# A change to a kernel

A Trainium2 kernel in raw Bass. Each change is traced through the code before it is run; then its result is given, and at the end why.

## The inputs

The reference program's inputs, by name, type and shape:

~~~text
x: float32 [16, 256, 256]
ctx_768: float32 [16, 256, 192]
g_xattn: float32 [1]
g_ffn: float32 [1]
L0_xattn_Wv: float32 [128, 256]
L0_xattn_bv: float32 [128]
L0_xattn_Wt: float32 [128, 192]
L0_xattn_bt: float32 [128]
L0_ffn_router_w: float32 [256, 16]
L0_ffn_expert_bias: float32 [16]
L0_ffn_shared_w1: float32 [1, 256, 1024]
L0_ffn_shared_w2: float32 [1, 256, 1024]
L0_ffn_shared_w3: float32 [1, 1024, 256]
L0_ffn_routed_w1: float32 [16, 256, 256]
L0_ffn_routed_w2: float32 [16, 256, 256]
L0_ffn_routed_w3: float32 [16, 256, 256]
~~~

## The kernel

This version passes the check below. Parts that the changes do not touch are left out, as marked.

~~~python
import concourse.bass as bass
from concourse import mybir
from contextlib import ExitStack
P = 128
def flamingo_block(nc, x, x_t, ctx_t, g_xattn, g_ffn, wv_t, bv, wt_t, bt, router_w, expert_bias,
                   shared_w1, shared_w2, shared_w3, routed_w1, routed_w2, routed_w3, out):
    F32, F16, I32, U32 = mybir.dt.float32, mybir.dt.float16, mybir.dt.int32, mybir.dt.uint32
    ALU = mybir.AluOpType
    ACT = mybir.ActivationFunctionType
    AX = mybir.AxisListType
    ds = bass.ds
    B, S, D = x.shape
    TOK = B * S
    NT = TOK // P
    CW = 512
    TPC = CW // P
    NC = TOK // CW
    KD = D // P
# ... lines 19 to 21 left out
    E = router_w.shape[1]
    SH = shared_w1.shape[2]
    J = SH // P
    RH = routed_w1.shape[2]
    PARTS = 2
    PR = P // PARTS
    NRUN = -(-((2 * TOK + E * (PR - 1)) // PR) // PARTS)
    NRUN += NRUN % 2
    NBLK = -(-NRUN // 8) * 8
    NW = NBLK // 4
    NH = PARTS * NRUN
    NRING = 4
    WE = 2 * KD * RH + (RH // P) * D
    WH = WE // 2
    W3E = 2 * KD * RH
    WSH = 2 * KD * SH + J * D
    W3S = 2 * KD * SH
    WSCALE = 64.0
    LN_EPS = 1e-5
    INV_EPS = 1e8
# ... lines 42 to 48 stand in the diff
    ctx = ExitStack()
    with ctx:
        def sb(name, shape, dt):
            return ctx.enter_context(nc.sbuf_tensor(name, shape, dt))
        def sem(name):
            return ctx.enter_context(nc.semaphore(name))
        X = sb("X", [P, NT, D], F32)
        WR = sb("WR", [P, E * 2 * WE], F16)
        WS = sb("WS", [P, 2, WSH], F16)
        XTC = sb("XTC", [P, 2, 2, KD, CW], F16)
        GS = sb("GS", [P, 2, 2, CW], F16)
        SIL = sb("SIL", [P, 2, CW], F32)
# ... lines 61 to 67 stand in the diff
        LOWS = ROWS16[:, 0:NRING * 4 * PR].rearrange("p (g i n) -> p g i n", g=NRING, i=4)
        HIGHS = ROWS16[:, NRING * 4 * PR:NRING * 4 * (PR + NH)].rearrange("p (g i n) -> p g i n", g=NRING, i=4)
        TABLE = ROWS[:, 4, 0:NH]
        XTB = sb("XTB", [P, 4, 2, KD, P], F16)
        GT = sb("GT", [P, 2, 2, RH // P, P], F16)
        ident = sb("ident", [P, P], F32)
        before = sb("before", [P, P], F32)
        ones = sb("ones", [P, P], F32)
        wv = sb("wv", [P, KD, H], F32)
        wt_all = sb("wt", [P, 2, H], F32)
        wt = wt_all[0:KT]
        rw = sb("rw", [P, KD, 2 * E], F32)
        LTS = sb("LTS", [P, P], F32)
# ... lines 81 to 102 left out
        row64 = sb("row64", [P, PR], F16)
        half64 = sb("half64", [P, NH], F16)
        lowf = sb("lowf", [P, 2, NT], F32)
        highf = sb("highf", [P, 2, NT], F32)
        blk_word = sb("blk_word", [1, PARTS * NW], I32)
        row_iota = sb("row_iota", [P, PARTS], F32)
        pack = sb("pack", [P, NW], F32)
# ... lines 110 to 123 left out
        TT = arena([TOK])
        SQT = arena([2, CW])
        XT01 = arena([2 * KD, CW])
        VT = arena([CW])
        SQV = arena([CW])
        M = arena([TPC, D])
        SLOT = 2 * WE
        arena_at[0] = E * SLOT - 2 * 2 * TOK
        CTX_FROM = -(-arena_at[0] // SLOT)
        CTX = arena([2, TOK])
        rows_f = ROWS[:, :, :].rearrange("p a b -> p (a b)").rearrange("p (s k n) -> p s k n", s=2, k=KD)
        XT = [XT01[:, 0:KD, :], XT01[:, KD:2 * KD, :], rows_f[:, 0], rows_f[:, 1], SIL[:, :, :], G[:, :, :]]
        SDROW = GS[:, :, :, :].rearrange("p a b n -> p (a b n)").bitcast(F32)
        BVR = GT[:, :, :, :, :].rearrange("p a b k n -> p (a b k n)").bitcast(F32)[:, 0:H]
        BV4 = XTB[:, 0:2, :, :, :].rearrange("p a b k n -> p (a b k n)").bitcast(F32).rearrange("p (i h) -> p i h", i=TPC)
        stage_f = STAGE[:, :, :].rearrange("p a b -> p (a b)")
        XL2 = stage_f[:, 0:TPC * D].rearrange("p (a b) -> p a b", a=TPC)
        X2T = stage_f[:, TPC * D:TPC * D + KD * CW].rearrange("p (a b) -> p a b", a=KD)
        XHL = stage_f[:, TPC * D + KD * CW:TPC * D + 2 * KD * CW].bitcast(F16)\
            .rearrange("p (a k n) -> p a k n", a=2, k=KD)
        stage_h = stage_f.bitcast(F16)
# ... lines 145 to 164 left out
        CUT_ORDER = [(e - 1, raw_slot(e)) for e in range(CTX_FROM, E)] + [(E - 1, STAGE[:, 0, :])]
        EARLY = len(CUT_ORDER) - 1
        CUT_ORDER += [(e - 1, raw_slot(e)) for e in range(UNDER + 1, CTX_FROM - 1)] + [(CTX_FROM - 2, STAGE[:, 1, :])]
        LATE = len(CUT_ORDER)
# ... lines 169 to 176 left out
        bf = sb("bf", [P, E], F32)
        ea = sb("ea", [P, E], F32)
        base_row = sb("base_row", [P, E], F32)
        lowi = sb("lowi", [P, 2, NT], I32)
        ended = sb("ended", [P, PARTS, E], F32)
        bef = sb("bef", [P, PARTS], F32)
# ... lines 183 to 189 stand in the diff
                 (wv[:, :, :].rearrange("p k h -> p (k h)").bitcast(F16),
                  wt_all[:, :, :].rearrange("p k h -> p (k h)").bitcast(F16)))
        ld_text = sem("ld_text")
        ld_small = sem("ld_small")
        ld_ctx = [sem(f"ld_ctx{i}") for i in range(5)]
        ld_x = [sem(f"ld_x{i}") for i in range(4)]
# ... lines 196 to 200 left out
        c_table = sem("c_table")
# ... lines 202 to 220 left out
        ld_xt = [sem(f"ld_xt{c}") for c in range(NC)]
        s1 = sem("s1")
        v_mm = sem("v_mm")
# ... lines 224 to 238 left out
        xl2 = sem("xl2")
        t2 = sem("t2")
        x2f = sem("x2f")
        x2t = sem("x2t")
        hl2 = sem("hl2")
        r_mm = sem("r_mm")
# ... lines 245 to 250 stand in the diff
        r = sem("r")
        ohs_ready = sem("ohs_ready")
        rank = sem("rank")
        compared = sem("compared")
        summed = sem("summed")
        folding = sem("folding")
        folded = sem("folded")
        idx_ok = sem("idx_ok")
        routed_ok = sem("routed_ok")
        pad_zero = sem("pad_zero")
        ld_xtc = [sem(f"ld_xtc{i}") for i in range(2)]
        s_h = sem("s_h")
# ... lines 263 to 266 left out
        s_y = sem("s_y")
        s_glo0 = sem("s_glo0")
        s_base = sem("s_base")
        products = sem("products")
        bef_ready = sem("bef_ready")
        word_mm = sem("word_mm")
        ld_raw = [sem(f"ld_raw{i}") for i in range(E)]
        w_hi = sem("w_hi")
        w_lo = sem("w_lo")
# ... lines 276 to 284 stand in the diff
        b_tg = sem("b_tg")
        b_ghi = sem("b_ghi")
        b_glo = sem("b_glo")
        b_y = sem("b_y")
        b_yev = sem("b_yev")
        st_y = [sem(f"st_y{i}") for i in range(4)]
# ... lines 291 to 294 left out
        NWP = NC - 2
        WP = WSH // NWP
        assert NWP * WP == WSH
        LAST = NC - 1
        HW = CW // 2
        NORM_TILES = ((0, NT // 4), (NT // 4, NT))
        NCA = NC // 2
        NSA = NCA * J
        POOL_FROM, POOL_TO = 2, J + 2
# ... lines 304 to 316 stand in the diff
            e = (w >> (4 * (b % 4 + 2))) & (E - 1)
            return WR[:, :].rearrange("p (e h n) -> p e h n", e=E, h=2)[:, ds(e, 1), :, :]\
                .rearrange("p a h n -> p (a h) n")
        block = ctx.enter_context(nc.Block())
        @block.sync
        def _(sp):
# ... lines 323 to 325 left out
            def load_xt(c):
                sp.dma_start(XT[c % 6], xt_k[:, :, c * CW:(c + 1) * CW]).then_inc(ld_xt[c], 16)
            ctx_k = ctx_t.rearrange("(k p) n -> p k n", p=KT)
            pieces = (0, CW, 2 * CW, 4 * CW, 6 * CW, TOK)
# ... lines 330 to 354 left out
            for w, at in ((shared_w1, 0), (shared_w2, KD * SH)):
                sp.dma_start(SHST[:, at:at + KD * SH].rearrange("p (k n) -> p k n", k=KD),
                             w[0].rearrange("(k p) n -> p k n", p=P)).then_inc(ld_shared, 16)
            sp.dma_start(SHST[:, W3S:WSH].rearrange("p (j n) -> p j n", j=J),
# ... lines 359 to 361 left out
            def load_raw(m):
                e, raw = CUT_ORDER[m]
                at = raw[:, 0:W3E].rearrange("p (k w n) -> p k w n", k=KD, w=2)
                for w, a in enumerate((routed_w1, routed_w2)):
                    sp.dma_start(at[:, :, w, :], a[e:e + 1, :, :].rearrange("e (k p) n -> p (e k) n", p=P))\
                        .then_inc(ld_raw[m], 16)
                sp.dma_start(raw[:, W3E:WE].rearrange("p (k n) -> p k n", n=D),
# ... lines 369 to 376 stand in the diff
                sp.wait_ge(v_mm, c - 5)
                load_xt(c)
            sp.wait_ge(t_mm, NC)
            for c in range(NC):
                store_chunk(c)
                if c < EARLY:
                    load_raw(c)
                else:
                    sp.wait_ge(st_xt, 2 * 16)
                    u = c - EARLY
# ... lines 387 to 415 stand in the diff
                sp.dma_start(out_tiles[:, ds(c * TPC, TPC), :], X[:, ds(c * TPC, TPC), :]).then_inc(st_out, 16)
            for h in range(2):
                sp.wait_ge(s_base, based(LAST) + h)
                t = LAST * TPC + 2 * h
                sp.dma_start(out_tiles[:, t:t + 2, :], X[:, t:t + 2, :]).then_inc(st_out, 16)
            sp.wait_ge(st_out, (NC + 1) * 16)
            for u in range(4):
                sp.wait_ge(st_y[u], blocks_in_slot(u) * 16)
        @block.gpsimd
        def _(pool):
            pool.memset(rw[:, :, :], 0.0).then_inc(rw_pad, 1)
            pool.memset(ident[:, :], 0.0).then_inc(c_mem, 1)
# ... lines 428 to 430 left out
            pool.iota(tokid[:, :], pattern=[[P, NT]], base=-(TOK // 2), channel_multiplier=1,
# ... lines 432 to 437 left out
            pool.affine_select(out=ident[:, :], in_=ident[:, :], compare_op=ALU.not_equal, fill=1.0,
# ... lines 439 to 444 left out
            for k in range(6):
                pool.wait_ge(c_mem, 3 + k)
                pool.affine_select(out=pack[:, :], in_=pack[:, :], compare_op=ALU.not_equal, fill=float(E ** k),
                                   base=2 - k, pattern=[[-4, NW]], channel_multiplier=1).then_inc(c_mem, 1)
            pool.memset(SDROW, 0.0).then_inc(sdrow_zero, 1)
            pool.wait_ge(ld_small, NSMALL)
            pool.tensor_tensor(BV4, ident[:, 0:TPC].unsqueeze(2).to_broadcast([P, TPC, H]),
                               BVR.unsqueeze(1).to_broadcast([P, TPC, H]), ALU.mult).then_inc(bv4_ready, 1)
            def cut(c):
                pool.wait_ge(x2t, c * 2 + 2)
                pool.sem_inc(pool_apart, 1)
                pool.tensor_tensor(XHL[:, 1], X2T, XHL[:, 0], ALU.subtract).then_inc(hl2, 1)
            with pool.Fori(0, NC) as c:
                cut(c)
            for n in range(POOL_FROM, POOL_TO):
                pool.wait_ge(s_ghi, n + 1)
                hi, lo = GATED[n % 3]
                pool.tensor_tensor(lo, G[:, n % 2, :], hi, ALU.subtract).then_inc(s_glo0, 1)
                if n == 6:
                    pool.wait_ge(ohs_ready, 1)
                    pool.tensor_tensor(SEL, OH[0], SCS, ALU.mult)
                    pool.tensor_tensor(RE, OH[1], SCS, ALU.mult).then_inc(products, 1)
            pool.wait_ge(idx_ok, 1)
            pool.wait_ge(st_rows, NC * 16)
# ... lines 469 to 482 stand in the diff
                if t >= 4:
                    pool.wait_ge(cmb, 2 * (t - 3))
                for k in range(2):
                    pool.indirect_dma_start(out=YG[:, u, k, :], out_offset=None, in_=yrow,
                                            in_offset=bass.IndirectOffsetOnAxis(
                                                ap=posi[:, k, t:t + 1].bitcast(U32), axis=0))\
# ... lines 489 to 492 left out
        def _(act):
            act.preload_act_table(ACT.Sqrt)
            act.wait_ge(ld_text, 32)
            def text(c):
                u = c % 2
                act.wait_ge(t_mm, c + 1)
                act.activation(TT[:, c * CW:(c + 1) * CW], bank[u][:, :], ACT.Identity, bias=btc[:, :])
# ... lines 500 to 506 left out
            def deviation_rows(i):
                act.wait_ge(sd_t, i + 1)
                for b, at, n in (((3, 0, 2 * P),), ((3, 2 * P, 2 * P), (4, 4 * P, 4 * P)))[i]:
                    last = act.activation(SDROW[0:TPC, at:at + n], bank[b][0:TPC, at % CW:at % CW + n], ACT.Copy)
                last.then_inc(sdrow_ready, 1)
            def lead_v(c, first=False):
                act.wait_ge(v_mm, c + 1)
# ... lines 514 to 518 left out
                act.activation(VT, bank[5][:, :], ACT.Copy, scale=tg[:, 0:1]).then_inc(v_sq, 1)
# ... lines 520 to 524 left out
            def scales(c, first=False):
                act.wait_ge(rv_ready, c + 1)
                act.wait_ge(rb, c + 1)
                for u in range(2):
                    if not first:
                        act.wait_ge(added, c * 2 + (u - 1))
                    for i in range(2):
                        last = act.activation(M[:, 2 * u + i, :], bank[6][:, u * D:(u + 1) * D], ACT.Copy,
                                              scale=rv[:, 2 * u + i:2 * u + i + 1])
                    last.then_inc(m_ready, 1)
            def lag(c, first=False):
                for u in range(2):
# ... lines 537 to 541 left out
                    half = bank[3 + u][:, :].rearrange("p (k n) -> p k n", k=KD)
                    act.activation(X2T[:, :, u * D:(u + 1) * D], half, ACT.Copy).then_inc(x2f, 1)
                    act.activation(XHL[:, 0, :, u * D:(u + 1) * D], half, ACT.Copy).then_inc(x2t, 1)
            def logits(c, at, first=False):
# ... lines 546 to 548 left out
                act.activation(LTS[:, :], at, ACT.Copy).then_inc(lt_out, 1)
            def weights_hi(c):
                act.activation(WS[:, 0, ds(c * WP, WP)], SHST[:, ds(c * WP, WP)], ACT.Copy, scale=WSCALE)\
# ... lines 552 to 567 left out
            act.wait_ge(t_norm, NC)
# ... lines 569 to 584 left out
            with act.Fori(2, LAST) as c:
# ... lines 586 to 592 left out
            scales(LAST)
            lag(LAST - 1)
            def silu(n, j, first=False):
                a = j % 2
                act.wait_ge(s_h, n + 1)
# ... lines 598 to 600 left out
            def hidden_hi(n, j):
                a = j % 2
                act.wait_ge(s_g, n + 1)
                if n >= 3:
                    act.wait_ge(s_y, n - 2)
                act.activation(GATED[n % 3][0], G[:, a, :], ACT.Copy).then_inc(s_ghi, 1)
            def routed_hi(m, h):
# ... lines 608 to 612 left out
                act.activation(WR[:, e * SLOT + h * WH:e * SLOT + (h + 1) * WH], raw[:, h * WH:(h + 1) * WH],
                               ACT.Copy, scale=WSCALE).then_inc(w_hi, 1)
# ... lines 615 to 617 left out
            deviation(LAST)
            act.preload_act_table(ACT.Silu)
            logits(LAST - 1, bank[6][:, 0:P])
# ... lines 621 to 623 left out
            lag(LAST)
            silu(2, 2)
            logits(LAST, bank[6][:, P:2 * P])
# ... lines 627 to 630 left out
            act.wait_ge(r_mm, NC)
# ... lines 632 to 634 left out
            for n in range(4, NSE):
                silu(n, n % J)
                hidden_hi(n, n % J)
                for p in range(half, half + CUTS[n]):
                    if p == 2 * LATE:
                        act.wait_ge(routed_ok, 1)
                    routed_hi(p // 2, p % 2)
                half += CUTS[n]
                if n % J == J - 1:
# ... lines 644 to 655 stand in the diff
                    act.wait_ge(b_g, b - 1)
                act.activation(SIL[:, u, 0:RH], bank[u][:, 0:RH], ACT.Silu, scale=1.0 / WSCALE).then_inc(b_sil, 1)
            def g_hi(b, u, first=False):
                act.wait_ge(b_tg, b + 1)
                if not first:
# ... lines 661 to 694 stand in the diff
            for h in range(2):
                part = slice(h * HW, (h + 1) * HW)
                act.activation(SIL[:, a, part], HIDDEN[a][0][:, part], ACT.Silu, scale=1.0 / WSCALE).then_inc(s_sil, 1)
            act.wait_ge(s_y, n - 2)
            for h in range(2):
                part = slice(h * HW, (h + 1) * HW)
                act.wait_ge(s_g, n + 1 + h)
                act.activation(GATED[n % 3][0][:, part], G[:, a, part], ACT.Copy).then_inc(s_ghi, 1)
        @block.vector
        def _(dve):
# ... lines 705 to 714 left out
            def variances(i):
                tiles = slice(*NORM_TILES[i])
                dve.tensor_tensor(gsum[:, tiles], st[:, tiles, 1], st[:, tiles, 4], ALU.subtract)
                link1(dve.tensor_tensor(var1[:, tiles], st[:, tiles, 2], st[:, tiles, 5], ALU.add))
                dve.tensor_scalar(gsum[:, tiles], gsum[:, tiles], 0.5, None, ALU.mult)
                link1(dve.tensor_scalar(var1[:, tiles], var1[:, tiles], 1.0 / D, LN_EPS, ALU.mult, ALU.add))
# ... lines 721 to 735 left out
            def attend(c):
                for u in range(2):
                    dve.wait_ge(dot, c * 2 + (u + 1))
                    dve.wait_ge(m_ready, c * 2 + (u + 1))
                    for i in range(2):
                        last = dve.scalar_tensor_tensor(out=M[:, 2 * u + i, :], in0=M[:, 2 * u + i, :],
                                                        scalar=clip1[:, ds(c * TPC + (2 * u + i), 1)],
                                                        in1=bank[u][:, i * D:(i + 1) * D],
                                                        op0=ALU.min, op1=ALU.mult)
                    last.then_inc(cos_done, 1)
            def add_attention(c):
                for u in range(2):
                    dve.wait_ge(cos_done, c * 2 + (u + 1))
                    xs = X[:, ds(c * TPC + 2 * u, 2), :]
                    dve.tensor_tensor(xs, xs, M[:, 2 * u:2 * u + 2, :], ALU.add).then_inc(added, 1)
            def statistics2(c):
                for u in range(2):
                    dve.wait_ge(added, c * 2 + (u + 1))
                    dve.sem_inc(dve_apart, 1)
                    for i in range(2):
                        last = dve.bn_stats(st2[:, 2 * u + i, :],
                                            X[:, ds(c * TPC + (2 * u + i), 1), :].rearrange("p a n -> p (a n)"))
# ... lines 758 to 761 left out
                for i in range(TPC):
                    last = dve.bn_aggr(mv2[:, i, :], st2[:, i, :])
                last.then_inc(s2_aggr, 1)
            def normalise2(c, first=False):
                dve.wait_ge(sd2_ready, c + 1)
                dve.reciprocal(rs2[:, :], sd2[:, :]).then_inc(s2_rs, 1)
# ... lines 768 to 774 stand in the diff
                                             mv2[:, k, 0:1], rs2[:, k:k + 1], ALU.subtract, ALU.mult)
                last.then_inc(xl2, 1)
            def weights_lo(c):
                dve.wait_ge(ws_hi, c + 1)
                dve.scalar_tensor_tensor(out=WS[:, 1, ds(c * WP, WP)], in0=SHST[:, ds(c * WP, WP)], scalar=WSCALE,
                                         in1=WS[:, 0, ds(c * WP, WP)], op0=ALU.mult, op1=ALU.subtract)\
# ... lines 781 to 786 left out
            for k in range(KD):
                last = dve.scalar_tensor_tensor(out=wv[:, k, :], in0=bank[6][:, 0:H], scalar=-1.0 / D, in1=wv[:, k, :],
# ... lines 789 to 813 left out
            with dve.Fori(2, LAST) as c:
# ... lines 815 to 862 left out
            def sum_experts():
# ... lines 864 to 868 left out
                link(dve.tensor_tensor(base_row[:, :], ea[:, :], bf[:, :], ALU.subtract))
# ... lines 870 to 875 left out
            def table_slots():
# ... lines 877 to 879 left out
                link(dve.tensor_tensor(highf[:, :, :], POSF, lowf[:, :, :], ALU.subtract))
# ... lines 881 to 894 left out
            def indices():
                dve.wait_ge(folded, 1)
                dve.tensor_scalar(idx[:, 0:NRUN], bank[7][:, NH:NH + NRUN], float(TOK // 2), None, ALU.add)\
                    .then_inc(idx_ok, 1)
            def block_experts():
                for s in range(PARTS):
                    last = dve.tensor_scalar(ended[:, s, :], ea[:, :], row_iota[:, s:s + 1], None, ALU.is_le)
                link(last)
                link(dve.tensor_reduce(bef[:, :], ended[:, :, :], AX.X, ALU.add))
                dve.tensor_scalar(bef[:, :], bef[:, :], float(E - 1), None, ALU.min).then_inc(bef_ready, 1)
# ... lines 905 to 912 stand in the diff
                    xs = X[:, ds(c * TPC + k, 1), :].rearrange("p a n -> p (a n)")
                    last = dve.scalar_tensor_tensor(out=xs, in0=SHARED_ROWS[k // 2][:, (k % 2) * D:(k % 2 + 1) * D],
                                                    scalar=tgs[:, :], in1=xs, op0=ALU.mult, op1=ALU.add)
                last.then_inc(s_base, 1)
            def add_routed(t, slot, count, chunks):
                dve.wait_ge(yg[slot], count)
                dve.wait_ge(s_base, chunks)
                xs = X[:, ds(t, 1), :].rearrange("p a n -> p (a n)")
                for k in range(2):
                    if k == 1:
                        dve.wait_ge(cmb, t * 2 + 1)
                    dve.scalar_tensor_tensor(out=xs, in0=YG[:, slot, k, :], scalar=gate[:, k, ds(t, 1)],
# ... lines 925 to 936 left out
            def hidden_lo(n, j):
# ... lines 938 to 940 left out
                dve.tensor_tensor(lo, G[:, a, :], hi, ALU.subtract).then_inc(s_glo, 1)
            def routed_lo(m, h):
# ... lines 943 to 947 left out
                dve.scalar_tensor_tensor(out=WR[:, at + WE:at + WE + WH], in0=raw[:, h * WH:(h + 1) * WH],
                                         scalar=WSCALE, in1=WR[:, at:at + WH], op0=ALU.mult, op1=ALU.subtract)\
                    .then_inc(w_lo, 1)
            attend(LAST)
            add_attention(LAST)
            statistics2(LAST)
            gate_hidden(0, 0, True)
            deviations2(LAST)
            normalise2(LAST)
# ... lines 957 to 981 left out
            add_shared(0)
# ... lines 983 to 993 left out
            for n in range(J + 5, NSE):
                gate_hidden(n, n % J, pool=n - 1 - POOL_FROM if n - 2 < POOL_TO else None)
                if n == J + 6:
                    block_words()
                if n % J == 1:
                    add_shared(n // J - 1)
                if n < FIRST_GROUP + NG:
                    compare(n - FIRST_GROUP)
                if n == FIRST_GROUP + NG + 1:
                    table()
                if n == FIRST_GROUP + NG + 2:
                    indices()
                if n >= POOL_TO:
                    hidden_lo(n, n % J)
# ... lines 1008 to 1017 stand in the diff
                    dve.wait_ge(b_tg, b - 1)
                dve.scalar_tensor_tensor(out=G[:, u, 0:RH], in0=bank[u][:, RH:2 * RH], scalar=1.0 / WSCALE,
                                         in1=SIL[:, u, 0:RH], op0=ALU.mult, op1=ALU.mult).then_inc(b_g, 1)
            def g_lo(b, u):
                dve.wait_ge(b_ghi, b + 1)
                dve.tensor_tensor(GT[:, u, 1], GB[u][:, 0:RH].rearrange("p (k n) -> p k n", k=RH // P),
                                  GT[:, u, 0], ALU.subtract).then_inc(b_glo, 1)
            def rows(b):
                u = b % 4
                dve.wait_ge(b_y, b + 1)
                if b >= 4:
                    dve.wait_ge(st_y[u], b // 4 * 16)
                dve.tensor_copy(YS[:, u, :], YB[b % 2][:, 0:D]).then_inc(b_yev, 1)
            def odd_first(b, w, first=False):
                if not first:
                    dve.wait_ge(b_h, b - 1)
# ... lines 1034 to 1044 stand in the diff
                        w = dve.value_load(blk_word[0:1, ds(NW + (b + 2) // 4, 1)])
                    odd_first(b + 2, w)
                gated(b, 0, b == 0)
# ... lines 1048 to 1064 stand in the diff
            hidden_lo(NSE, NSE % J)
            rows(NRUN - 1)
# ... lines 1067 to 1073 stand in the diff
                    add_routed(t, t % 4, (t // 4 + 1) * 32, based((n - 1) // J - 1))
                done += TILES.get(n, 0)
            n, a = NC * J - 1, (J - 1) % 2
            dve.wait_ge(s_ghi, n - 1)
            for h in range(2):
                part = slice(h * HW, (h + 1) * HW)
# ... lines 1080 to 1082 left out
            for h in range(2):
# ... lines 1084 to 1086 left out
                dve.tensor_tensor(lo[:, part], G[:, a, part], hi[:, part], ALU.subtract).then_inc(s_glo, 1)
            dve.wait_ge(cmb, 2 * NT)
            for h in range(2):
                dve.wait_ge(s_y, n + 1 + h)
                for k in (2 * h, 2 * h + 1):
                    xs = X[:, LAST * TPC + k, :]
                    last = dve.scalar_tensor_tensor(out=xs, in0=SHARED_ROWS[h][:, (k % 2) * D:(k % 2 + 1) * D],
# ... lines 1094 to 1096 left out
        def _(pe):
# ... lines 1098 to 1107 left out
            def text(c):
# ... lines 1109 to 1113 left out
                for k in range(2):
                    last = pe.matmul(bank[u][:, :], wt[:, k, :], CTX[0:KT, k, c * CW:(c + 1) * CW],
# ... lines 1116 to 1119 left out
            def column_sums():
                for k in range(KD):
                    last = pe.matmul(bank[6][:, 0:H], ones[:, :], wv[:, k, :], start=(k == 0), stop=(k == KD - 1))
                last.then_inc(cs_mm, 1)
            def deviation_rows(i):
                pe.wait_ge(sd1_ready, i + 1)
                for c in ((0, 1), range(2, NC))[i]:
                    last = pe.transpose(bank[3 + c // 4][0:TPC, c % 4 * P:(c % 4 + 1) * P],
                                        tmp1[:, c * TPC:(c + 1) * TPC], ident[:, :])
                last.then_inc(sd_t, 1)
            def values(c, first=False):
# ... lines 1131 to 1136 left out
                for k in range(KD):
# ... lines 1138 to 1143 left out
                last.then_inc(v_mm, 1)
            def row_norms(c, first=False):
# ... lines 1146 to 1149 left out
                for i in range(TPC):
                    last = pe.matmul(bank[6][:, i * P:(i + 1) * P], rt[:, ds(c * TPC + i, 1)].to_broadcast([P, P]),
                                     ident[:, :], start=True, stop=True)
# ... lines 1153 to 1160 left out
            def dots(c, first=False, logits=None):
                pe.wait_ge(v_sq, c + 1)
                for u in range(2):
# ... lines 1164 to 1167 left out
                    for i in range(2):
                        last = pe.matmul(bank[u][:, i * D:(i + 1) * D], VT[:, (2 * u + i) * P:(2 * u + i + 1) * P],
                                         TT[:, ds(c * CW + u * S, S)], start=True, stop=True)
                    last.then_inc(dot, 1)
            def transpose2(c):
                pe.wait_ge(xl2, c + 1)
                for u in range(2):
# ... lines 1175 to 1178 left out
                    for k in range(KD):
                        for i in range(2):
                            last = pe.transpose(bank[3 + u][:, k * D + i * P:k * D + (i + 1) * P],
                                                XL2[:, 2 * u + i, k * P:(k + 1) * P], ident[:, :])
                    last.then_inc(t2, 1)
            def router(c, at):
# ... lines 1185 to 1187 left out
                for k in range(KD):
                    for i in range(TPC):
                        last = pe.matmul(at[32 * i:32 * i + 32, :], rw[:, k, :], X2T[:, k, i * P:(i + 1) * P],
                                         start=(k == 0), stop=(k == KD - 1), tile_position=(0, 32 * i))
                last.then_inc(lt_mm, 1)
            def router_rows(c):
                pe.wait_ge(lt_out, c + 1)
                pe.matmul(bank[7][:, ds(c * (TPC * E), TPC * E)], LTS[:, :],
                          ident[:, :].rearrange("p (i s) -> p i s", s=32)[:, :, 0:E],
# ... lines 1197 to 1209 left out
            t_norms(LAST)
# ... lines 1211 to 1224 left out
            for c in range(2, LAST):
# ... lines 1226 to 1233 left out
            dots(LAST, logits=LAST - 2)
            router_rows(LAST - 2)
            transpose2(LAST - 1)
# ... lines 1237 to 1251 left out
            def fold():
                pe.wait_ge(folding, 1)
                by_part = TABLE.rearrange("p (b s) -> p b s", s=PARTS)
                for s in range(PARTS):
                    for k in range(PARTS):
                        last = pe.matmul(bank[7][s * PR:(s + 1) * PR, NH:NH + NRUN],
                                         ident[:, k * PR:(k + 1) * PR], by_part[:, :, s],
# ... lines 1259 to 1261 left out
            def words():
                pe.wait_ge(bef_ready, 1)
                for s in range(PARTS):
                    last = pe.matmul(bank[6][0:1, s * NW:(s + 1) * NW], bef[0:NBLK, s:s + 1], pack[0:NBLK, :],
                                     start=True, stop=True)
                last.then_inc(word_mm, 1)
            def hidden(n, u, j, first=False, load=None, products=(0, 1)):
                a = j % 2
                if load is not None:
                    pe.wait_ge(ld_xtc[u], load)
                if not first:
                    pe.wait_ge(s_g, n - 1)
                for w in products:
                    acc = HIDDEN[a][w]
                    for k in range(KD):
                        at = (w * KD + k) * SH + j * P
                        for m, (wx, xx) in enumerate(((0, 0), (0, 1), (1, 0))):
                            last = pe.matmul(acc[:, :], WS[:, wx, at:at + P], XTC[:, u, xx, k, :],
                                             start=(k == 0 and m == 0), stop=(k == KD - 1 and m == 2))
                if 1 in products:
                    last.then_inc(s_h, 1)
            def shared_rows(n, j, evacuated=None, half=None):
# ... lines 1284 to 1288 left out
                else:
                    pe.wait_ge(s_glo, n + (1 - (POOL_TO - POOL_FROM) + (half or 0)))
                if evacuated is not None:
                    pe.wait_ge(s_base, evacuated)
                at = W3S + j * D
                for i in range(TPC) if half is None else (2 * half, 2 * half + 1):
# ... lines 1295 to 1302 stand in the diff
                shared_rows(n, n % J, based(n // J - 1) if n % J == 0 and n > 0 else None)
            def steps(start, end, with_routing=False):
                for n in range(start, end):
                    c, j = n // J, n % J
                    hidden(n, c % 2, j, load=(c // 2 * 16 + 16) if j == 0 else None)
                    if with_routing and FIRST_GROUP + 1 <= n <= FIRST_GROUP + NG:
# ... lines 1309 to 1317 left out
            pe.wait_ge(v_sq, NC)
            pe.wait_ge(vn_sq, NC)
            hidden(0, 0, 0, first=True, load=16)
            pe.wait_ge(m_ready, 2 * NC)
            router(LAST - 1, bank[6][:, 0:P])
            pe.wait_ge(cos_done, 2 * NC)
            hidden(1, 0, 1, first=True)
            hidden(2, 0, 2)
            router_rows(LAST - 1)
            transpose2(LAST)
            hidden(3, 0, 3)
            router(LAST, bank[6][:, P:2 * P])
            pe.wait_ge(x2t, 2 * NC)
            late_rows(0)
            router_rows(LAST)
            late_rows(1)
            steps(4, NSE, with_routing=True)
            late_rows(NSE - 2)
            LAST_WORD = (NRUN - 1) // 4 * 4 - 2
            def experts(i):
                w = pe.value_load(blk_word[0:1, ds(i, 1)])
                return [(w >> (4 * k)) & (E - 1) for k in range(6)]
# ... lines 1340 to 1356 stand in the diff
                for k in range(KD):
                    at = k * 2 * RH
                    hi = weights(e, at, 2 * RH), W12[:, u, 0, at:at + 2 * RH]
                    lo = weights(e, WE + at, 2 * RH), W12[:, u, 1, at:at + 2 * RH]
                    for m, (xx, w) in enumerate(((0, hi), (0, lo), (1, hi))):
                        for s in range(PARTS):
                            part = slice(s * PR, (s + 1) * PR)
                            last = pe.matmul(bank[u][part, :], XTB[:, b % 4, xx, k, part], w[s],
                                             start=(k == 0 and m == 0), stop=(k == KD - 1 and m == 2),
                                             tile_position=(0, s * PR))
                last.then_inc(b_h, 1)
            def hidden_transpose(b):
# ... lines 1369 to 1371 left out
                for k in range(RH // P):
                    last = pe.transpose(GB[b % 2][:, k * P:(k + 1) * P], G[:, b % 2, k * P:(k + 1) * P], ident[:, :])
                last.then_inc(b_tg, 1)
            def block_rows(b, e):
# ... lines 1376 to 1378 left out
                if b >= 2:
                    pe.wait_ge(b_yev, b - 1)
                for k in range(RH // P):
                    at = W3E + k * D
                    hi = weights(e, at, D), W3[:, u, 0, k * D:(k + 1) * D]
                    lo = weights(e, WE + at, D), W3[:, u, 1, k * D:(k + 1) * D]
                    for m, (gx, w) in enumerate(((0, hi), (0, lo), (1, hi))):
                        for s in range(PARTS):
                            part = slice(s * PR, (s + 1) * PR)
                            last = pe.matmul(YB[u][part, 0:D], GT[:, u, gx, k, part], w[s],
                                             start=(k == 0 and m == 0), stop=(k == RH // P - 1 and m == 2),
# ... lines 1390 to 1398 stand in the diff
                if b % 4 == 0:
                    es = experts(b // 4)
# ... lines 1401 to 1420 stand in the diff
            late_rows(NC * J - 2)
            for h in range(2):
                shared_rows(NC * J - 1, J - 1, half=h)
_INS = ["x", "x_t", "ctx_t", "g_xattn", "g_ffn", "wv_t", "bv", "wt_t", "bt", "router_w", "expert_bias",
        "shared_w1", "shared_w2", "shared_w3", "routed_w1", "routed_w2", "routed_w3"]
def kernel(x, ctx_768, g_xattn, g_ffn, L0_xattn_Wv, L0_xattn_bv, L0_xattn_Wt, L0_xattn_bt, L0_ffn_router_w,
# ... lines 1427 to 1439 left out
    for name, a in zip(_INS, given):
        a = np.ascontiguousarray(a)
        arrays[f"in_{name}"] = a
        args.append(nc.dram_tensor(f"in_{name}", a.shape, mybir.dt.from_np(a.dtype), kind="ExternalInput").ap())
    args.append(nc.dram_tensor("out", tuple(x.shape), mybir.dt.float32, kind="ExternalOutput").ap())
# ... lines 1445 to 1447 left out
~~~

## The check

Each version is built for the chip and then run in the instruction-level simulator with its race detector on. The run must end, and the outputs must be finite and agree with the reference within bounds. A version can fail by a data race, a semaphore race, a deadlock, NaN or inf, wrong values, a read of memory that it has not written, or a refusal by the build. The simulator fills memory that was never written with NaN and refuses most reads of bytes that still belong to an earlier tile. The race detector takes semaphore waits and drains, with what follows from them, as order. Queue order serves between TensorE's matmuls and transposes, except in the row-tile case below; on another engine it does not order a compute instruction's write after an earlier compute instruction's read, whatever the distance. It also counts as data races, when nothing orders them, two engines on one PSUM bank and 32-partition quadrant, reads included; two matmuls from different row tiles of one tiling mode into one bank and quadrant; and two Pool instructions in which different Q7 cores both read or both write the same 16 partitions, the cores being counted from each operand's start partition. A wait on an engine's compute instruction covers its earlier compute instructions. Most reads of SBUF or PSUM bytes last written under another tensor's name are refused, padding included.

## Change 1, to the kernel above

~~~diff
--- before.py
+++ after.py
@@ -42,7 +42,7 @@
     TINY = 1e-30
     x_tiles = x.rearrange("b s d -> (b s) d").rearrange("(t p) d -> p t d", p=P)
     out_tiles = out.rearrange("b s d -> (b s) d").rearrange("(t p) d -> p t d", p=P)
-    xrow = nc.dram_tensor("xrow", (TOK, D), F32, kind="Internal").ap()
+    xrow = nc.dram_tensor("xrow", (TOK, 2 * D), F16, kind="Internal").ap()
     xtd = nc.dram_tensor("xtd", (NC * P, 2 * KD * CW), F16, kind="Internal").ap()
     yrow = nc.dram_tensor("yrow", (NRUN * P, D), F32, kind="Internal").ap()
     xrow_tiles = xrow.rearrange("(t p) d -> p t d", p=P)
@@ -61,7 +61,8 @@
         G = sb("G", [P, 2, CW], F32)
         STAGE = sb("STAGE", [P, 2, WE], F32)
         ROWS = sb("ROWS", [P, 8, D], F32)
-        XG = ROWS[:, 0:4, :]
+        XG = ROWS[:, 0:4, :].rearrange("p t d -> p (t d)").bitcast(F16).rearrange("p (t n) -> p t n", t=4)
+        XR = ROWS[:, :, :].rearrange("p t d -> p (t d)").bitcast(F16).rearrange("p (u t n) -> p u t n", u=2, t=TPC)
         YS = ROWS[:, 4:8, :]
         YG = ROWS[:, :, :].rearrange("p (t k) d -> p t k d", k=2)
         ROWS16 = ROWS[:, :, :].rearrange("p a b -> p (a b)").bitcast(F16)
@@ -183,7 +184,6 @@
         bank = [ctx.enter_context(nc.psum_tensor(f"bank{i}", [P, CW], F32)) for i in range(8)]
         HIDDEN = ((bank[2], bank[5]), (bank[0], bank[1]))
         SHARED_ROWS = (bank[3], bank[4])
-        XB = (bank[2], bank[5])
         GB = (bank[3], bank[6])
         YB = (bank[4], bank[7])
         GATED = ((GS[:, 0, 0, :], GS[:, 0, 1, :]), (GS[:, 1, 0, :], GS[:, 1, 1, :]),
@@ -245,6 +245,7 @@
         rw_pad = sem("rw_pad")
         lt_mm = sem("lt_mm")
         lt_out = sem("lt_out")
+        xr_in = [sem(f"xr_in{i}") for i in range(2)]
         st_rows = sem("st_rows")
         st_xt = sem("st_xt")
         sig = sem("sig")
@@ -276,9 +277,7 @@
         odd_w12 = sem("odd_w12")
         odd_w3 = sem("odd_w3")
         xg = [sem(f"xg{i}") for i in range(4)]
-        b_tx = sem("b_tx")
-        b_xhi = sem("b_xhi")
-        b_xlo = sem("b_xlo")
+        xt_in = [sem(f"xt_in{i}") for i in range(4)]
         b_h = sem("b_h")
         b_sil = sem("b_sil")
         b_g = sem("b_g")
@@ -304,13 +303,12 @@
         def blocks_in_slot(u):
             return (NRUN - u + 3) // 4
         FIRST_GROUP, NG = J + 3, NT // 2
-        EX = 4
-        NSE = NSA + EX
+        NSE = NSA + J
         def based(c):
-            return c + 1 if c < NCA else c + 2
-        CUTS = [0] * (J + 5) + [1] * 12 + [2] * 10 + [0]
+            return c + 1
+        CUTS = [0] * (J + 5) + [1] * 20 + [2] * 6 + [0]
         assert len(CUTS) == NSE and sum(CUTS) == 2 * E
-        FIRST, LEFT = NSE + 4, NC * J - 1 - (NSE + 4)
+        FIRST, LEFT = NSE + 3, NC * J - 1 - (NSE + 3)
         TILES = {FIRST + q: (q + 1) * NT // LEFT - q * NT // LEFT for q in range(LEFT)}
         assert sum(TILES.values()) == NT
         def odd_half(w, b):
@@ -369,8 +367,6 @@
                              routed_w3[e:e + 1, :, :].rearrange("e (k p) n -> p (e k) n", p=P))\
                     .then_inc(ld_raw[m], 16)
             def store_chunk(c):
-                sp.wait_ge(xl2, c + 1)
-                sp.dma_start(xrow_tiles[:, ds(c * TPC, TPC), :], XL2).then_inc(st_rows, 16)
                 sp.wait_ge(hl2, c + 1)
                 sp.dma_start(xtd[ds(c * P, P), :], XHL.rearrange("p a k n -> p (a k n)")).then_inc(st_xt, 16)
             for c in (6, 7):
@@ -387,29 +383,44 @@
                     if u < 2:
                         sp.dma_start(XTC[:, u, :, :, :].rearrange("p a k n -> p (a k n)"),
                                      xtd[u * P:(u + 1) * P, :]).then_inc(ld_xtc[u], 16)
-            sp.wait_ge(st_rows, NC * 16)
             sp.wait_ge(st_xt, NC * 16)
             sp.wait_ge(added, 2 * NC)
             sp.wait_ge(r_mm, NC)
             for m in range(EARLY, LATE):
                 load_raw(m)
-            sp.wait_ge(routed_ok, 1)
-            for m in range(LATE, E - 1):
-                load_raw(m)
+            def turn_chunk(c):
+                if c >= 2:
+                    sp.wait_ge(st_rows, (c - 1) * 16)
+                for m in range(2 * KD):
+                    sp.dma_start_transpose(XR[:, c % 2, :, m * P:(m + 1) * P],
+                                           xtd[c * P:(c + 1) * P, m * CW:(m + 1) * CW]).then_inc(xr_in[c % 2], 16)
+            def store_rows(c):
+                sp.wait_ge(xr_in[c % 2], (c // 2 + 1) * (2 * KD * 16))
+                sp.dma_start(xrow_tiles[:, c * TPC:(c + 1) * TPC, :], XR[:, c % 2, :, :]).then_inc(st_rows, 16)
+            sp.wait_ge(v_mm, 4)
+            turn_chunk(0)
+            for c in range(NC):
+                if c + 1 < NC:
+                    turn_chunk(c + 1)
+                store_rows(c)
+                if c == NC // 2:
+                    sp.wait_ge(routed_ok, 1)
+                    for m in range(LATE, E - 1):
+                        load_raw(m)
             sp.wait_ge(w_lo, 2 * EARLY + 2)
             load_raw(E - 1)
-            def store_block(i, u):
-                sp.wait_ge(b_yev, i * 4 + (u + 1))
-                sp.dma_start(yrow[ds(i * (4 * P) + u * P, P), :], YS[:, u, :]).then_inc(st_y[u], 16)
-            with sp.Fori(0, NRUN // 4) as i:
-                for u in range(4):
-                    store_block(i, u)
-            for b in range(NRUN // 4 * 4, NRUN):
-                store_block(b // 4, b % 4)
-            for u in range(2):
-                sp.wait_ge(s_h, (NCA + 1 + u) * J)
-                sp.dma_start(XTC[:, u, :, :, :].rearrange("p a k n -> p (a k n)"),
-                             xtd[(NC - 2 + u) * P:(NC - 1 + u) * P, :]).then_inc(ld_xtc[u], 16)
+            def turn_block(b):
+                u = b % 4
+                sp.wait_ge(xg[u], 16 * (b // 4 + 1))
+                if b >= 4:
+                    sp.wait_ge(b_h, b - 3)
+                sp.dma_start_transpose(XTB[:, u, :, :, :].rearrange("p a k n -> p (a k) n"), XG[:, u, :])\
+                    .then_inc(xt_in[u], 16)
+            for b in range(NRUN):
+                turn_block(b)
+            sp.wait_ge(s_h, (NC - 2) * J)
+            sp.dma_start(XTC[:, LAST % 2, :, :, :].rearrange("p a k n -> p (a k n)"),
+                         xtd[LAST * P:NC * P, :]).then_inc(ld_xtc[LAST % 2], 16)
             for c in range(LAST):
                 sp.wait_ge(s_base, based(c))
                 sp.wait_ge(cmb, c * (2 * TPC) + 2 * TPC)
@@ -469,14 +480,14 @@
             def fetch(b):
                 u = b % 4
                 if b >= 4:
-                    pool.wait_ge(b_tx, b - 3)
+                    pool.wait_ge(xt_in[u], b // 4 * 16)
                 pool.indirect_dma_start(out=XG[:, u, :], out_offset=None, in_=xrow,
                                         in_offset=bass.IndirectOffsetOnAxis(
                                             ap=idx[:, b:b + 1].bitcast(U32), axis=0)).then_inc(xg[u], 16)
             for b in range(NRUN):
                 fetch(b)
-            pool.wait_ge(b_tx, NRUN)
             for u in range(4):
+                pool.wait_ge(xt_in[u], blocks_in_slot(u) * 16)
                 pool.wait_ge(st_y[u], blocks_in_slot(u) * 16)
             def bring(t):
                 u = t % 4
@@ -644,12 +655,6 @@
                     c = n // J
                     act.dma_start(XTC[:, c % 2, :, :, :].rearrange("p a k n -> p (a k n)"),
                                   xtd[(c + 2) * P:(c + 3) * P, :]).then_inc(ld_xtc[c % 2], 16)
-            def x_hi(b):
-                act.wait_ge(b_tx, b + 1)
-                if b >= 4:
-                    act.wait_ge(b_h, b - 3)
-                act.activation(XTB[:, b % 4, 0], XB[b % 2][:, 0:KD * P].rearrange("p (k n) -> p k n", k=KD), ACT.Copy)\
-                    .then_inc(b_xhi, 1)
             def r_silu(b, u, first=False):
                 act.wait_ge(b_h, b + 1)
                 if not first:
@@ -661,34 +666,41 @@
                     act.wait_ge(b_y, b - 1)
                 act.activation(GT[:, u, 0], GB[u][:, 0:RH].rearrange("p (k n) -> p k n", k=RH // P), ACT.Copy)\
                     .then_inc(b_ghi, 1)
+            def store_block(b):
+                u = b % 4
+                act.wait_ge(b_yev, b + 1)
+                act.dma_start(yrow[b * P:(b + 1) * P, :], YS[:, u, :]).then_inc(st_y[u], 16)
             def odd_second(b, w, first=False):
                 if not first:
                     act.wait_ge(b_y, b - 1)
                 act.activation(W3[:, b % 2], odd_half(w, b)[:, :, W3E:WE], ACT.Copy).then_inc(odd_w3, 1)
             act.wait_ge(s_g, NSE)
-            x_hi(0)
-            x_hi(1)
             act.wait_ge(routed_ok, 1)
             act.wait_ge(w_lo, 2 * E)
+            w = act.value_load(blk_word[0:1, ds(NW, 1)])
+            odd_second(0, w, True)
+            odd_second(1, w, True)
             for b in range(0, NRUN, 2):
                 r_silu(b, 0, b == 0)
                 r_silu(b + 1, 1, b == 0)
-                if b == 0:
-                    x_hi(2)
-                    x_hi(3)
-                if b % 4 == 0:
-                    w = act.value_load(blk_word[0:1, ds(NW + b // 4, 1)])
-                odd_second(b, w, b == 0)
+                if b > 0:
+                    if b % 4 == 0:
+                        w = act.value_load(blk_word[0:1, ds(NW + b // 4, 1)])
+                    odd_second(b, w)
                 g_hi(b, 0, b == 0)
                 g_hi(b + 1, 1, b == 0)
-                if b + 4 < NRUN:
-                    x_hi(b + 4)
-                    x_hi(b + 5)
-                odd_second(b + 1, w, b == 0)
+                if b > 0:
+                    store_block(b - 2)
+                    store_block(b - 1)
+                    odd_second(b + 1, w)
             act.wait_ge(b_g, NRUN)
             for n in range(NSE, NC * J - 1):
                 silu(n, n % J)
+                if n == NSE:
+                    store_block(NRUN - 2)
                 hidden_hi(n, n % J)
+                if n == NSE:
+                    store_block(NRUN - 1)
             n, a = NC * J - 1, (J - 1) % 2
             act.wait_ge(s_h, n + 1)
             act.wait_ge(s_g, n - 1)
@@ -768,7 +780,6 @@
                 dve.wait_ge(s2_rs, c + 1)
                 if not first:
                     dve.wait_ge(t2, c * 2)
-                    dve.wait_ge(st_rows, c * 16)
                 for k in range(TPC):
                     last = dve.tensor_scalar(XL2[:, k, :],
                                              X[:, ds(c * TPC + k, 1), :].rearrange("p a n -> p (a n)"),
@@ -905,8 +916,8 @@
             def block_words():
                 dve.wait_ge(word_mm, 1)
                 dve.tensor_copy(blk_word[:, :], bank[6][0:1, 0:PARTS * NW]).then_inc(routed_ok, 1)
-            def add_shared(c, combined=None, steps=J):
-                dve.wait_ge(s_y, c * J + steps)
+            def add_shared(c, combined=None):
+                dve.wait_ge(s_y, c * J + J)
                 if combined is not None:
                     dve.wait_ge(cmb, combined)
                 for k in range(TPC):
@@ -1008,10 +1019,6 @@
                 for p in range(half, half + CUTS[n]):
                     routed_lo(p // 2, p % 2)
                 half += CUTS[n]
-            def x_lo(b):
-                dve.wait_ge(b_xhi, b + 1)
-                dve.tensor_tensor(XTB[:, b % 4, 1], XB[b % 2][:, 0:KD * P].rearrange("p (k n) -> p k n", k=KD),
-                                  XTB[:, b % 4, 0], ALU.subtract).then_inc(b_xlo, 1)
             def gated(b, u, first=False):
                 dve.wait_ge(b_sil, b + 1)
                 if not first:
@@ -1034,11 +1041,9 @@
                 dve.tensor_copy(W12[:, b % 2], odd_half(w, b)[:, :, 0:W3E]).then_inc(odd_w12, 1)
             dve.wait_ge(routed_ok, 1)
             w = dve.value_load(blk_word[0:1, ds(NW, 1)])
-            x_lo(0)
             odd_first(0, w, True)
-            x_lo(1)
             odd_first(1, w, True)
-            add_shared(NCA, steps=EX)
+            add_shared(NCA)
             for b in range(0, NRUN, 2):
                 if b + 2 < NRUN:
                     if (b + 2) % 4 == 0:
@@ -1048,17 +1053,11 @@
                 gated(b + 1, 1, b == 0)
                 if b + 2 < NRUN:
                     odd_first(b + 3, w)
-                if b == 0:
-                    x_lo(2)
-                    x_lo(3)
-                else:
+                if b > 0:
                     rows(b - 2)
                     rows(b - 1)
                 g_lo(b, 0)
                 g_lo(b + 1, 1)
-                if b + 4 < NRUN:
-                    x_lo(b + 4)
-                    x_lo(b + 5)
             dve.wait_ge(b_tg, NRUN)
             gate_hidden(NSE, NSE % J)
             rows(NRUN - 2)
@@ -1067,7 +1066,7 @@
             done = 0
             for n in range(NSE + 1, NC * J - 1):
                 gate_hidden(n, n % J)
-                if n % J == 1:
+                if n % J == 1 and n // J - 1 > NCA:
                     add_shared(n // J - 1, combined=2 * done)
                 hidden_lo(n, n % J)
                 for t in range(done, done + TILES.get(n, 0)):
@@ -1295,8 +1294,8 @@
                     acc = SHARED_ROWS[i // 2][:, (i % 2) * D:(i % 2 + 1) * D]
                     for m, (gx, wx) in enumerate(((0, 0), (0, 1), (1, 0))):
                         last = pe.matmul(acc, GATED[n % 3][gx][:, i * P:(i + 1) * P], WS[:, wx, at:at + D],
-                                         start=(n in (NSE, n - j) and m == 0 and i % 2 == 0),
-                                         stop=((j == J - 1 or n == NSE - 1) and m == 2),
+                                         start=(j == 0 and m == 0 and i % 2 == 0),
+                                         stop=(j == J - 1 and m == 2),
                                          skip_group_check=True)
                 last.then_inc(s_y, 1)
             def late_rows(n):
@@ -1340,17 +1339,9 @@
             def weights(e, at, n):
                 return WR[:, :].rearrange("p (e n) -> p e n", e=E)[:, ds(e, 1), at:at + n]\
                     .rearrange("p a n -> p (a n)")
-            def block_transpose(b):
-                slot = b % 4
-                pe.wait_ge(xg[slot], 16 * (b // 4 + 1))
-                if b >= 2:
-                    pe.wait_ge(b_xlo, b - 1)
-                for k in range(KD):
-                    last = pe.transpose(XB[b % 2][:, k * P:(k + 1) * P], XG[:, slot, k * P:(k + 1) * P], ident[:, :])
-                last.then_inc(b_tx, 1)
             def block_hidden(b, e):
                 u = b % 2
-                pe.wait_ge(b_xlo, b + 1)
+                pe.wait_ge(xt_in[b % 4], 16 * (b // 4 + 1))
                 pe.wait_ge(odd_w12, b + 1)
                 if b >= 2:
                     pe.wait_ge(b_g, b - 1)
@@ -1390,9 +1381,7 @@
                                              tile_position=(0, s * PR))
                 last.then_inc(b_y, 1)
             pe.wait_ge(s_g, NSE)
-            block_transpose(0)
             late_rows(NSE - 1)
-            block_transpose(1)
             pe.wait_ge(routed_ok, 1)
             pe.wait_ge(w_lo, 2 * E)
             for b in range(0, NRUN, 2):
@@ -1401,20 +1390,15 @@
                 block_hidden(b, es[b % 4 + 2])
                 block_hidden(b + 1, es[b % 4 + 3])
                 if b == 0:
-                    block_transpose(2)
-                    block_transpose(3)
                     pe.wait_ge(s_base, NCA + 1)
                 else:
                     block_rows(b - 2, es[b % 4])
                     block_rows(b - 1, es[b % 4 + 1])
                 hidden_transpose(b)
                 hidden_transpose(b + 1)
-                if b + 4 < NRUN:
-                    block_transpose(b + 4)
-                    block_transpose(b + 5)
-            hidden(NSE, NCA % 2, EX)
+            hidden(NSE, (NCA + 1) % 2, 0, load=(NCA + 1) // 2 * 16 + 16)
             block_rows(NRUN - 2, es[NRUN - 2 - LAST_WORD])
-            hidden(NSE + 1, NCA % 2, EX + 1)
+            hidden(NSE + 1, (NCA + 1) % 2, 1)
             block_rows(NRUN - 1, es[NRUN - 1 - LAST_WORD])
             pe.wait_ge(b_yev, NRUN)
             steps(NSE + 2, NC * J)
~~~

### Trace

1. Hunks in order.
- `xrow` becomes (TOK, 2*D) F16.
- `XG` becomes an F16 view of `ROWS[:, 0:4]`. `XR`, a new F16 view, covers all of `ROWS`.
- `XB` (banks 2 and 5) goes.
- Semaphores `xr_in` and `xt_in` are added; `b_tx`, `b_xhi`, `b_xlo` go.
- `NSE` becomes NSA + J; `based`, `CUTS`, `FIRST` and `LEFT` change with it.
- SP: the `XL2` store goes. `turn_chunk`, `store_rows` and `turn_block` arrive, the first and the last as DMA transposes. The yrow stores leave SP, and one late XTC load remains.
- Pool: `fetch` waits on `xt_in`.
- ACT: `x_hi` goes, `store_block` arrives, and `odd_second` is reordered.
- DVE: the `st_rows` wait in `normalise2` and `x_lo` go; the `add_shared` arguments change.
- PE: `block_transpose` goes, the start/stop flags become per j, and the `hidden(NSE..)` arguments change.

2. Sizes. `X2T[:, :, u * D:(u + 1) * D]` is fed from a 512-column bank split by KD, so D = 256 and KD = 2. SP loads xt chunks up to 7, and `bank[3 + c // 4]` covers NC in two banks, so NC = 8, NT = 32, NCA = 4. The old assert gives J + 28 = 4J + 4, so J = 8. The old CUTS sum is 12 + 20 = 32 = 2E, so E = 16. PR = 64 and NRUN = 72, hence NH = 144 and NW = 18.

3. Asserts. The new CUTS length is 13 + 20 + 6 + 1 = 40 = NSE and its sum is 20 + 12 = 32. FIRST = 43 and LEFT = 63 - 43 = 20. TILES telescopes to 32. All three hold.

4. Transpose shapes. `ROWS` holds 8*256 fp32, or 4096 F16, so `XR` is [128, 2, 4, 512]. Slice m of xtd is [128, 512], transposed to [128, 4, 128] at columns m*128. The dtype is 2-byte, the destination is SBUF, and 128 is a multiple of 16, as the Trainium skill's DMA page requires. The rows become hi k0, hi k1, lo k0, lo k1, and `turn_block` returns them to `(a k)` order in `XTB`. Could two transposing streams meet? Every transpose shown is issued on SP, and the ACT DMAs shown are plain copies, so one stream remains.

5. XR's own rotation. `turn_chunk(2)` waits for `st_rows` 16 with only store 0 issued. `turn_chunk(7)` waits for 96, with stores 0 to 5 issued. `store_rows(7)` waits for `xr_in[1]` at 4*64 = 256. Each count is the complete sum of all DMAs issued on that semaphore, so partial completions cannot satisfy it early. The xtd reads follow `sp.wait_ge(st_xt, NC * 16)`.

6. Who else owns `ROWS` while XR fills? `rows_f` holds `XT[2]` and `XT[3]`, i.e. chunks 2 and 3. `sp.wait_ge(v_mm, 4)` covers their value matmuls, and the earlier `r_mm` wait is already well past that phase. That old user is closed.

7. The second user is the ranking work. `LOWS = ROWS16[:, 0:NRING * 4 * PR]` takes F16 elements 0 to 1023 and `HIGHS` elements 1024 to 3327; `TABLE` is `ROWS[:, 4, 0:NH]`. `XR[:, 0]` is elements 0 to 2047 and `XR[:, 1]` is 2048 to 4095. So every LOWS and HIGHS slot lies under XR. Question: are the compares finished before the first turn, or the turns stored before the first compare?

8. SP side by hand. After `r_mm`, `turn_chunk(0)` is issued. Then c = 0 turns 1 and stores 0, and so on; c = 4 turns 5, stores 4, then `sp.wait_ge(routed_ok, 1)`. Chunks 6 and 7 are turned only after that. No SP line waits on `compared`, `summed`, `folding` or `folded` before a turn. `routed_ok` comes from `block_words`, which needs `word_mm`, a product of `bef` and `pack`; it says nothing about the compares that DVE runs after it.

9. DVE side. FIRST_GROUP = 11 and NG = 16. The printed loop starts at n = 13. There `n < FIRST_GROUP + NG` holds, so it calls compare(2). At n = 14 `block_words()` increments `routed_ok`, then compare(3) runs, and so on to compare(15) at n = 26; `table()` follows at 28. Thus compares stand on both sides of `routed_ok` in DVE order. Turn 6 writes `XR[:, 0]` and turn 7 writes `XR[:, 1]` after `routed_ok`, alongside compares 3 to 15 writing the ring.

10. Could an unseen wait in `compare` close this? Its body (within lines 881 to 894) is left out and untouched by the diff. `xr_in` is new, so an unchanged body cannot wait on it. The existing signal that counts finished stores, and with them their turns, is `st_rows`. Were compare(2) to wait for all eight stores, SP would sit at `routed_ok` with five stores, and DVE could not reach n = 14: a hang. A lesser count at compare(3) and later cannot cover turns 6 and 7. So neither of these hidden waits makes this safe. Before the change `ROWS` had no DMA writer in this window, so no such wait was needed and the hang is the less likely reading.

11. The consequence: a DMA transpose and a DVE compare write the same bytes, and the PE sums read the ring, with nothing between them. Values would suffer as well, but the overlap itself is a race.

12. The removed waits. `normalise2` lost `st_rows` because XL2 is no longer stored; its remaining shown reader is PE, guarded by `t2`. `b_tx` for XG reuse is replaced by `xt_in[u]` at b//4*16: fetch(4) waits for 16, meaning turn_block(0) has landed. XTB reuse waits `b_h, b - 3`, and block_hidden waits `xt_in`. These close.

13. ACT's new order. At b = 2, odd_second(2) needs `b_y` 1, from block_rows(0), whose W3 was filled up front. store_block(0) needs rows(0), which DVE issues after odd_first(5), and that needs `b_h` 4, already issued by PE. rows(4) needs store 0. No cycle appears.

14. XTC. ACT loads chunk 6 at n = 39 under the new NSE. SP loads chunk 7 into slot 1 after `s_h` 48, the end of chunk 5. `hidden(NSE)` waits `ld_xtc[1]` at 48: chunks 1, 3 and 5. Correct.

15. Weighing. The block pipeline looks sound. The decisive fault is XR lying over LOWS and HIGHS while turns 6 and 7, and probably earlier ones, run unordered with the compares. A data race report is the forecast; a hang would need an `st_rows` wait inside the unseen compare.

Verdict before the run: it fails with a data race (chance of passing: 5 in 100).

### Result

The version failed with a data race.

~~~text
RaceCondition: Single-core race (core 0)
WRITE(ROWS) without proper synchronization with prior op READ(ROWS) that updates st_rows to 16, but this WRITE only waited on st_rows >= 0. The prior op is SDMA packets on HWDGE queue of SP (qSPDynamicHW) engines 0,1,2,3,4,5,6,7,8,9,10,11,12,13,14,15 (#82 on engine 0).
Prior Instruction I-154 :  SP DMACopy wait:S[xr_in0]>=64 out=[dt.float16@xrow_set:[[512, 128], [65536, 4], [1, 512]]] in=[dt.float16@ROWS_set:[[4096, 128], [512, 4], [1, 512]]] queue=qSPDynamicHW mode=Copy oob_is_err=True cce_op=AluOpType.bypass single_packet=False ant_dge_precooked=True  update:S[st_rows]+=16
Current Instruction I-3781 : DVE TensorScalarPtr wait:S[c_table]>=1 out=[dt.float16@ROWS_set:[[4096, 128], [1, 64]]] in=[dt.float16@row64_set:[[64, 128], [1, 64]], dt.float32@lowf_set:[[64, 128], [1, 1]]] op0=AluOpType.is_equal reverse0=False op1=AluOpType.bypass reverse1=False apply_transpose=False is_tensor_scalar_addr=False is_scalar_tensor_tensor=False is_tensor_tensor_scan=False negate_second_output=False 
~~~

## Trying a fix

Steps 7 to 11 found this. I-154 is store 0 reading `XR`; I-3781 is a compare writing `LOWS`, its known `st_rows` bound 0. Compares need all eight stores. Step 10's hang requires moving `routed_ok` and its loads behind the stores, before adding DVE's wait.

~~~diff
--- before.py
+++ after.py
@@ -404,8 +404,7 @@
                     turn_chunk(c + 1)
                 store_rows(c)
-                if c == NC // 2:
-                    sp.wait_ge(routed_ok, 1)
-                    for m in range(LATE, E - 1):
-                        load_raw(m)
+            sp.wait_ge(routed_ok, 1)
+            for m in range(LATE, E - 1):
+                load_raw(m)
             sp.wait_ge(w_lo, 2 * EARLY + 2)
             load_raw(E - 1)
@@ -991,4 +990,5 @@
             table_slots()
             gate_hidden(9, 1, pool=6)
+            dve.wait_ge(st_rows, NC * 16)
             add_shared(0)
             block_experts()
~~~

DVE passes `st_rows` 128 only after every store, hence every turn, has landed; the compares and their PE readers follow. SP reaches those stores without `routed_ok`, so no cycle shows. The first compares are likely in the left-out lines after `add_shared(0)`, since `FIRST_GROUP` is 11. Remaining risks are a compare placed earlier, or a fault in the untested block pipeline where `x_lo` used to supply order. A pass is more likely than not. Chance of passing: 77 in 100.

The patched version passed the check.

The run confirms the order: all eight stores land before the compares write the rings. Placing the wait before `add_shared(0)` rested on left-out lines, and the pass bears it out. The patch cures the fault (not run on a chip). It gives up any overlap of turns and stores with `add_shared(0)` and what DVE does after it, and the issue of the `LATE` loads before turns 6 and 7. Neither hunk was tested alone.

## Why change 1 failed

The rule comes from the check and from the Trainium skill's architecture page: engines run independently, and only a semaphore orders them. A DMA queued on SP and a DVE compare that use the same bytes, at least one of them writing, therefore need a wait, or a chain of waits, between them.

In the kernel before the change the rows went out of `XL2`, so `ROWS` had no such reader during the compares. A chip would be harmed too: compare results could be stored in `xrow` as token rows (not run).

The trace in hindsight. The forecast was right. Steps 7 to 9 decided it, and they hold: `XR` over both rings, and no shown wait that puts the compares after the stores or all the turns after all the compares. Recounted: PR = 64 and NH = 144, so the rings end at element 1024 + 16 * 144 - 1 = 3327. Step 15 put turns 6 and 7 first and earlier ones as probable; the reported pair is store 0's read against a compare's write, the same overlap on an earlier pair. Step 10 reasoned about the left-out body of `compare`; the message settles it for the reported instruction, which is credited with no `st_rows` count. The hang that step 10 weighed did not come first. It remained a condition on the repair, and the patched version meets it by letting SP issue all eight stores before it waits for `routed_ok`.

To carry over. When a change gives a DMA staging view bytes of a shared buffer, list every other view of that buffer with its element range. For each pair of accesses that overlap, at least one of them a write, find the wait or explicit drain, or the chain of them, that puts one after the other; this covers the DMAs that fill the view as well as those that read it.
